# A change to a kernel

A Trainium2 kernel in Tile. Each change is traced through the code before it is run; then its result is given, and at the end why.

## The inputs

From the reference program:

~~~python
kernel_name = 'mk_seq_postln_d2_jaxref_r4_4921a9'
~~~

The reference program's inputs, by name, type and shape:

~~~text
L0_attn_x: float32 [8, 512, 256]
L0_attn_conv_w: float32 [3, 256, 4]
L0_attn_conv_b: float32 [3, 256]
L0_attn_wr_w: float32 [3, 256, 256]
L0_attn_wr_b: float32 [3, 256]
L0_attn_wi_w: float32 [3, 256, 256]
L0_attn_wi_b: float32 [3, 256]
L0_attn_log_a: float32 [3, 256]
L0_attn_wo_w: float32 [3, 256, 256]
L0_attn_norm_w: float32 [3, 256]
L0_attn_norm_out_w: float32 [256]
L0_ffn_Wg: float32 [256, 8]
L0_ffn_W1: float32 [8, 256, 512]
L0_ffn_W2: float32 [8, 512, 256]
L1_attn_Wq: float32 [256, 256]
L1_attn_Wk: float32 [256, 256]
L1_attn_Wv: float32 [256, 256]
L1_attn_rel_table: float32 [511, 16]
L1_attn_gamma: float32 [256]
L1_attn_beta: float32 [256]
L1_ffn_router_w: float32 [256, 16]
L1_ffn_router_b: float32 [16]
L1_ffn_w1: float32 [16, 256, 512]
L1_ffn_b1: float32 [16, 512]
L1_ffn_w2: float32 [16, 512, 256]
L1_ffn_b2: float32 [16, 256]
~~~

## The kernel

This version passes the check below. Parts that the changes do not touch are left out, as marked.

~~~python
import math
from contextlib import ExitStack
import numpy as np
import concourse.bass as bass
import concourse.tile as tile
from concourse import mybir
from concourse.masks import make_identity
F32 = mybir.dt.float32
I32 = mybir.dt.int32
AF = mybir.ActivationFunctionType
ALU = mybir.AluOpType
AX = mybir.AxisListType
PSUM = bass.MemoryType.PSUM
P = 128
B, S, D = 8, 512, 256
T = B * S
NC = T // P
DC = D // P
NL, KCONV = 3, 4
F = 512
FC = F // P
E0, E1, TOPK = 8, 16, 4
CAP = T // E0
H, HD, HP = 16, 16, 32
LN_EPS, RMS_EPS, ATT_EPS = 1e-5, 1e-6, 1e-3
LOG_LO, CUM_LO = math.log(1e-7), -80.0
CB, WRB, WIB, LA, NW, NPAR = 4, 5, 6, 7, 8, 9
def layernorm(nc, pool, dst, src, n, eps, name):
    st = pool.tile([P, n, 6], F32, tag=f"ln_st{n}", name=f"st_{name}")
    mv = pool.tile([P, n, 2], F32, tag=f"ln_mv{n}", name=f"mv_{name}")
    rs = pool.tile([P, n], F32, tag=f"ln_rs{n}", name=f"rs_{name}")
    for c in range(n):
        nc.vector.bn_stats(st[:, c, :], src[:, c, :])
    for c in range(n):
        nc.vector.bn_aggr(mv[:, c, :], st[:, c, :])
    nc.scalar.activation(rs, mv[:, :, 1], AF.Sqrt, bias=eps)
    nc.vector.reciprocal(rs, rs)
    for c in range(n):
        nc.vector.tensor_scalar(
            dst[:, c, :], src[:, c, :], mv[:, c, 0:1], rs[:, c : c + 1],
            ALU.subtract, ALU.mult,
        )
def transpose_tokens(nc, psum, tag, ident, xT, x_tok, group):
    for dc in range(DC):
        ps = psum.tile([P, 4 * P], F32, tag=tag, name=f"tp_{group}_{dc}")
        for j in range(4):
            nc.tensor.transpose(
                ps[:, j * P : (j + 1) * P],
                x_tok[:, group * 4 + j, dc * P : (dc + 1) * P],
                ident,
            )
        dst = xT[:, dc, group * 4 * P : (group + 1) * 4 * P]
        if dc == 0:
            nc.vector.tensor_copy(dst, ps)
        else:
            nc.scalar.copy(dst, ps)
def recurrent_layers(tc, x_tok, xT, ident, eps6, eps5, a):
    nc = tc.nc
    NB = 2
    W = NB * S
    NCH = W // P
    with ExitStack() as ctx:
        wp = ctx.enter_context(tc.tile_pool(name="rw", bufs=1))
        big = ctx.enter_context(tc.tile_pool(name="rbig", bufs=2))
        sm = ctx.enter_context(tc.tile_pool(name="rsm", bufs=2))
        psA = ctx.enter_context(tc.tile_pool(name="rpsA", bufs=2, space=PSUM))
        psB = ctx.enter_context(tc.tile_pool(name="rpsB", bufs=2, space=PSUM))
        psT = ctx.enter_context(tc.tile_pool(name="rpsT", bufs=2, space=PSUM))
        par = wp.tile([P, NL, DC, NPAR], F32, name="par")
# ... lines 70 to 76 left out
        for n in ("wr", "wi", "wo"):
            w[n] = wp.tile([P, NL, DC, D], F32, name=n)
# ... lines 79 to 82 left out
        nwb = wp.tile([P, D], F32, name="nwb")
        nc.scalar.dma_start(nwb, a["nw_last"].partition_broadcast(P))
        nob = wp.tile([P, D], F32, name="nob")
# ... lines 86 to 91 left out
        ones = wp.tile([P, 1], F32, name="ones")
        nc.vector.memset(ones, 1.0)
        hb = wp.tile([P, NL, DC, 2], F32, name="hb")
        nc.vector.tensor_scalar_mul(hb, par[:, :, :, WRB : WIB + 1], 0.5)
        la = par[:, :, :, LA]
        sp = wp.tile([P, NL, DC], F32, name="sp")
        lin = wp.tile([P, NL, DC], F32, name="lin")
# ... lines 99 to 102 left out
        nc.scalar.activation(sp, sp, AF.Ln, bias=ones)
        nc.vector.tensor_add(sp, sp, lin)
        nc.vector.tensor_scalar_max(sp, sp, 1e-30)
        neg4 = wp.tile([P, NL, DC], F32, name="neg4")
        pos4 = wp.tile([P, NL, DC], F32, name="pos4")
        neg8 = wp.tile([P, NL, DC], F32, name="neg8")
        mlim = wp.tile([P, NL, DC], F32, name="mlim")
        clim = wp.tile([P, NL, DC], F32, name="clim")
# ... lines 111 to 116 left out
        for l in range(NL):
            for q in range(T // W):
                tg = f"{l}_{q}"
                xc = big.tile([P, DC, W], F32, tag="xc", name=f"xc_{tg}")
# ... lines 121 to 132 left out
                R = big.tile([P, DC, W], F32, tag="R", name=f"R_{tg}")
                I = big.tile([P, DC, W], F32, tag="I", name=f"I_{tg}")
                for g, (wn, dst) in enumerate((("wr", R), ("wi", I))):
                    for oc in range(DC):
                        ps = psA.tile([P, W], F32, tag="gate", name=f"gate_{tg}_{g}_{oc}")
# ... lines 138 to 149 left out
                Q = big.tile([P, DC, W], F32, tag="Q", name=f"Q_{tg}")
                C = big.tile([P, DC, W], F32, tag="C", name=f"C_{tg}")
                En = big.tile([P, DC, W], F32, tag="E", name=f"E_{tg}")
# ... lines 153 to 177 left out
                for dc in range(DC):
                    for b in range(NB):
                        at = slice(b * S, (b + 1) * S)
                        nc.vector.tensor_tensor_scan(
                            En[:, dc, at], ones.to_broadcast([P, S]), I[:, dc, at],
                            0.0, ALU.mult, ALU.add,
                        )
                nc.gpsimd.tensor_mul(En, En, C)
                Y = big.tile([P, NCH, D], F32, tag="Y", name=f"Y_{tg}")
                ss = sm.tile([P, NCH], F32, tag="ss", name=f"ss_{tg}")
                for c in range(0, NCH, 2):
                    ps = psB.tile([P, 2, D], F32, tag="wo", name=f"wo_{tg}_{c}")
                    for j in range(2):
                        for dc in range(DC):
                            nc.tensor.matmul(
                                ps[:, j, :],
                                En[:, dc, (c + j) * P : (c + j + 1) * P],
# ... lines 195 to 199 left out
                    for j in range(2):
                        junk = sm.tile([P, D], F32, tag="junk", name=f"junk_{tg}_{c}_{j}")
                        nc.scalar.activation(
                            junk, Y[:, c + j, :], AF.Square, accum_out=ss[:, c + j : c + j + 1]
                        )
                nc.scalar.activation(ss, ss, AF.Sqrt, bias=eps6, scale=1.0 / D)
                nc.vector.reciprocal(ss, ss)
                if l < NL - 1:
                    for c in range(NCH):
                        nc.vector.tensor_scalar_mul(Y[:, c, :], Y[:, c, :], ss[:, c : c + 1])
                    for dc in range(DC):
                        for g in range(NCH // 4):
                            ps = psT.tile([P, 512], F32, tag="tp", name=f"tp_{tg}_{dc}_{g}")
                            for j in range(4):
                                nc.tensor.transpose(
                                    ps[:, j * P : (j + 1) * P],
                                    Y[:, 4 * g + j, dc * P : (dc + 1) * P],
                                    ident,
                                )
                            nc.scalar.mul(
                                xT[:, dc, q * W + g * 512 : q * W + (g + 1) * 512],
                                ps, par[:, l, dc, NW : NW + 1],
                            )
                    continue
                ss2 = sm.tile([P, NCH], F32, tag="ss2", name=f"ss2_{tg}")
                for c in range(NCH):
                    nc.vector.scalar_tensor_tensor(
                        Y[:, c, :], Y[:, c, :], ss[:, c : c + 1], nwb, ALU.mult, ALU.mult
                    )
                    junk = sm.tile([P, D], F32, tag="junk", name=f"junk2_{tg}_{c}")
                    nc.scalar.activation(
                        junk, Y[:, c, :], AF.Square, accum_out=ss2[:, c : c + 1]
                    )
                nc.scalar.activation(ss2, ss2, AF.Sqrt, bias=eps6, scale=1.0 / D)
                nc.vector.reciprocal(ss2, ss2)
                for c in range(NCH):
                    nc.vector.scalar_tensor_tensor(
                        Y[:, c, :], Y[:, c, :], ss2[:, c : c + 1], nob, ALU.mult, ALU.mult
                    )
                xs = x_tok[:, q * NCH : (q + 1) * NCH, :]
                nc.gpsimd.tensor_add(xs, xs, Y)
                layernorm(nc, sm, xs, xs, NCH, eps5, tg)
def experts(tc, ctx, pools, x_tok, xT, w1, w2, n, gate, bias=None):
    nc = tc.nc
    wp, hp, psH, psO = pools
    TB = 512
    for e in range(n):
        w1s = wp.tile([P, DC, F], F32, tag="w1", name=f"w1_{e}")
        nc.sync.dma_start(w1s, w1[e].rearrange("(dc p) f -> p dc f", p=P))
        w2s = wp.tile([P, FC, D], F32, tag="w2", name=f"w2_{e}")
        nc.sync.dma_start(w2s, w2[e].rearrange("(fc p) d -> p fc d", p=P))
        for t in range(T // TB):
            hT = hp.tile([P, FC, TB], F32, tag="hT", name=f"hT_{e}_{t}")
            for fc in range(FC):
                ps = psH.tile([P, TB], F32, tag="h", name=f"h_{e}_{t}_{fc}")
                for dc in range(DC):
                    nc.tensor.matmul(
                        ps,
                        w1s[:, dc, fc * P : (fc + 1) * P],
                        xT[:, dc, t * TB : (t + 1) * TB],
                        start=(dc == 0),
                        stop=(dc == DC - 1),
                    )
                if bias is None:
                    nc.scalar.activation(hT[:, fc, :], ps, AF.Gelu)
                else:
                    nc.scalar.activation(
                        hT[:, fc, :], ps, AF.Gelu, bias=bias[:, e * FC + fc : e * FC + fc + 1]
                    )
            for c2 in range(TB // P // 2):
                po = psO.tile([P, 2, D], F32, tag="o", name=f"o_{e}_{t}_{c2}")
                for j in range(2):
                    cl = 2 * c2 + j
                    for fc in range(FC):
                        nc.tensor.matmul(
                            po[:, j, :],
                            hT[:, fc, cl * P : (cl + 1) * P],
                            w2s[:, fc, :],
                            start=(fc == 0),
                            stop=(fc == FC - 1),
                        )
                for j in range(2):
                    c = t * (TB // P) + 2 * c2 + j
                    nc.vector.scalar_tensor_tensor(
                        x_tok[:, c, :], po[:, j, :], gate(e, c), x_tok[:, c, :],
                        ALU.mult, ALU.add,
                    )
def expert_choice_gates(nc, rp, psR, ident, x_tok_T, a, G):
    NS = NC // 2
    wg = rp.tile([P, DC, E0], F32, name="wg")
    nc.sync.dma_start(wg, a["Wg"].rearrange("(dc p) e -> p dc e", p=P))
    blk = rp.tile([P, P], F32, name="blk")
    nc.sync.dma_start(blk, a["c_blk"])
    low = rp.tile([P, P], F32, name="low")
    nc.sync.dma_start(low, a["c_low"])
    lg = psR.tile([P, NC, E0], F32, tag="r", name="lg0")
    for c in range(NC):
        for dc in range(DC):
# ... lines 298 to 301 left out
    ex = rp.tile([P, NC, E0], F32, name="ex0")
    st = rp.tile([P, NC], F32, name="st0")
# ... lines 304 to 308 left out
    pr = rp.tile([P, 2, E0, NS], F32, name="pr0")
# ... lines 310 to 315 left out
    pt_ps = psR.tile([P, 2 * P], F32, tag="r", name="pt_ps")
# ... lines 317 to 320 left out
    pt = rp.tile([P, 2 * P], F32, name="pt")
    nc.vector.tensor_copy(pt, pt_ps)
    thr = rp.tile([P, 1], I32, name="thr")
    nc.vector.memset(thr, 0)
    for bit in range(29, -1, -1):
        cand = rp.tile([P, 1], I32, tag="cand", bufs=2, name=f"cand{bit}")
        nc.vector.tensor_single_scalar(cand, thr, 1 << bit, ALU.bitwise_or)
        hit = rp.tile([P, 2 * P], F32, tag="hit", bufs=2, name=f"hit{bit}")
        cnt = rp.tile([P, 1], F32, tag="cnt", bufs=2, name=f"cnt{bit}")
# ... lines 330 to 332 left out
        tot = psR.tile([P, 1], F32, tag="r", name=f"tot{bit}")
        nc.tensor.matmul(tot, blk, cnt, start=True, stop=True)
        ge = rp.tile([P, 1], I32, tag="ge", bufs=2, name=f"ge{bit}")
# ... lines 336 to 340 left out
    sel = rp.tile([P, 2 * P], F32, name="sel")
    eq = rp.tile([P, 2 * P], F32, name="eq")
    rank = rp.tile([P, 2 * P], F32, name="rank")
    ngt = rp.tile([P, 1], F32, name="ngt")
    left = rp.tile([P, 1], F32, name="left")
    one = rp.tile([P, 1], F32, name="one")
    nc.vector.memset(one, 1.0)
    nc.vector.tensor_scalar(sel, pt, thr_f, None, ALU.is_gt, ALU.add, accum_out=ngt)
# ... lines 349 to 352 left out
    before = psR.tile([P, 1], F32, tag="r", name="before")
    nc.tensor.matmul(before, blk, ngt, start=True, stop=False)
# ... lines 355 to 358 left out
    sl_ps = psR.tile([P, 2 * P], F32, tag="r", name="sl_ps")
# ... lines 360 to 363 left out
    sl = rp.tile([P, 2, E0, NS], F32, name="sl")
    nc.vector.tensor_copy(sl.rearrange("p j e s -> p (j e s)"), sl_ps)
    desc = rp.tile([P, E0, NS], F32, name="desc")
    for e in range(E0):
        nc.vector.memset(desc[:, e, :], float(E0 - e))
    for jh in range(2):
        Sj, Pj, Gj = sl[:, jh], pr[:, jh], G[:, jh]
        def across(op, src, dst):
            nc.vector.tensor_reduce(dst, src.rearrange("p e s -> p s e"), AX.X, op)
        def spread(v):
            return v.unsqueeze(1).to_broadcast([P, E0, NS])
        top = rp.tile([P, NS], F32, tag="top", bufs=2, name=f"top{jh}")
        wgt = rp.tile([P, NS], F32, tag="wgt", bufs=2, name=f"wgt{jh}")
# ... lines 377 to 385 left out
def expert_choice_layer(tc, x_tok, xT, ident, eps5, a):
    nc = tc.nc
    with ExitStack() as ctx:
        rp = ctx.enter_context(tc.tile_pool(name="m0r", bufs=1))
        wp = ctx.enter_context(tc.tile_pool(name="m0w", bufs=2))
        hp = ctx.enter_context(tc.tile_pool(name="m0h", bufs=3))
        sm = ctx.enter_context(tc.tile_pool(name="m0s", bufs=2))
        psR = ctx.enter_context(tc.tile_pool(name="m0psR", bufs=2, space=PSUM))
        psH = ctx.enter_context(tc.tile_pool(name="m0psH", bufs=3, space=PSUM))
        psO = ctx.enter_context(tc.tile_pool(name="m0psO", bufs=3, space=PSUM))
        for g in range(NC // 4):
            transpose_tokens(nc, psH, "h", ident, xT, x_tok, g)
        G = rp.tile([P, 2, E0, NC // 2], F32, name="G0")
        expert_choice_gates(nc, rp, psR, ident, xT, a, G)
        def gate(e, c):
            return G[:, c % 2, e, c // 2 : c // 2 + 1]
        experts(tc, ctx, (wp, hp, psH, psO), x_tok, xT, a["W1"], a["W2"], E0, gate)
# ... lines 403 to 405 left out
def attention_layer(tc, x_tok, xT, ident, eps5, eps3, a):
    nc = tc.nc
    NQ = S // P
    VW = HD + 1
    with ExitStack() as ctx:
        wp = ctx.enter_context(tc.tile_pool(name="aw", bufs=1))
        qk = ctx.enter_context(tc.tile_pool(name="aqk", bufs=2))
        pp = ctx.enter_context(tc.tile_pool(name="ap", bufs=10))
        sm = ctx.enter_context(tc.tile_pool(name="as", bufs=2))
        wq = wp.tile([P, DC, H * HP], F32, name="wq")
        nc.sync.dma_start(wq, a["Wq"].rearrange("(dc p) o -> p dc o", p=P))
        wk = wp.tile([P, DC, H * HP], F32, name="wk")
        nc.sync.dma_start(wk, a["Wk"].rearrange("(dc p) o -> p dc o", p=P))
        wv = wp.tile([P, DC, D], F32, name="wv")
        nc.sync.dma_start(wv, a["Wv"].rearrange("(dc p) o -> p dc o", p=P))
        bt = wp.tile([P, 8, P], F32, name="bt")
        nc.sync.dma_start(bt, a["bt"].rearrange("p (i y) -> p i y", i=8))
        gam = wp.tile([P, D], F32, name="gam")
        nc.sync.dma_start(gam, a["gamma"].partition_broadcast(P))
        bet = wp.tile([P, D], F32, name="bet")
        nc.sync.dma_start(bet, a["beta"].partition_broadcast(P))
        krow = wp.tile([P, 1], F32, name="krow")
        nc.sync.dma_start(krow, a["c_krow"])
        V = wp.tile([P, NC, H, VW], F32, name="V")
        AO = wp.tile([P, NC, D], F32, name="AO")
        nc.gpsimd.memset(V[:, :, :, HD : HD + 1], 1.0)
        with ExitStack() as pre:
            psT = pre.enter_context(tc.tile_pool(name="apsT", bufs=3, space=PSUM))
            psV = pre.enter_context(tc.tile_pool(name="apsV", bufs=3, space=PSUM))
            for g in range(NC // 4):
                transpose_tokens(nc, psT, "t", ident, xT, x_tok, g)
                for c in range(4 * g, 4 * g + 4, 2):
                    ps = psV.tile([P, 2, D], F32, tag="o", name=f"v_{c}")
# ... lines 439 to 447 left out
            for h in range(H):
                bh = sm.tile([P, 7, 8, HD], F32, tag="bh", name=f"bh_{h}")
# ... lines 450 to 453 left out
                ps = psV.tile([P, NQ, B, HD], F32, tag="o", name=f"bv_{h}")
# ... lines 455 to 468 left out
        psA = ctx.enter_context(tc.tile_pool(name="apsA", bufs=3, space=PSUM))
        psB = ctx.enter_context(tc.tile_pool(name="apsB", bufs=3, space=PSUM))
        psO = ctx.enter_context(tc.tile_pool(name="apsO", bufs=1, space=PSUM))
        psM = ctx.enter_context(tc.tile_pool(name="apsM", bufs=1, space=PSUM))
        po = psO.tile([P, S], F32, name="po")
        nc.vector.memset(po, 0.0)
        nmx = [wp.tile([P, NQ, 4, HP], F32, name=f"nmx{i}") for i in range(2)]
# ... lines 476 to 479 left out
        def proj(u, n):
            b, g = units[u]
            wt = (wq, wk)[n]
            ps = psM.tile([P, S], F32, tag="m", name=f"qk_{u}_{n}")
# ... lines 484 to 488 left out
            if n == 0:
                qTs[u] = qk.tile([P, S], F32, tag="qT", name=f"qT_{u}")
                nc.scalar.mul(qTs[u], ps, D ** -0.5)
            else:
                kTs[u] = qk.tile([P, S], F32, tag="kT", bufs=3, name=f"kT_{u}")
                nc.scalar.activation(kTs[u], ps, AF.Identity, bias=krow)
        def scores(u, i):
            qc, pair = i // 2, i % 2
            for h4 in (2 * pair, 2 * pair + 1):
                r = slice(h4 * HP, (h4 + 1) * HP)
                ps = psA.tile([P, S], F32, tag="s", name=f"s_{u}_{i}_{h4}")
                nc.tensor.matmul(
                    ps, qTs[u][r, qc * P : (qc + 1) * P], kTs[u][r, :], start=True, stop=True
                )
                nc.vector.tensor_reduce(
                    nmx[u % 2][:, qc, h4, HD : HD + 1], ps, AX.X, ALU.max, negate=True
                )
        def maxima(u):
            ps = psM.tile([P, S], F32, tag="m", name=f"mx_{u}")
            for qc in range(NQ):
                nc.tensor.transpose(
                    ps[:, qc * P : (qc + 1) * P],
                    nmx[u % 2][:, qc].rearrange("p h r -> p (h r)"), ident,
                )
            qAs[u] = qk.tile([P, S], F32, tag="qA", name=f"qA_{u}")
            nc.vector.tensor_add(qAs[u], qTs[u], ps)
        def expo(u, i):
            kc, pair = i // 2, 1 - i % 2
            for h4 in (2 * pair, 2 * pair + 1):
                r = slice(h4 * HP, (h4 + 1) * HP)
                ps = psB.tile([P, S], F32, tag="t", name=f"t_{u}_{i}_{h4}")
                nc.tensor.matmul(
                    ps, kTs[u][r, kc * P : (kc + 1) * P], qAs[u][r, :], start=True, stop=True
                )
                pes[u, kc, h4] = pp.tile([P, S], F32, tag="pe", name=f"pe_{u}_{kc}_{h4}")
                nc.scalar.activation(pes[u, kc, h4], ps, AF.Exp)
        def weigh(u, kc):
            b, g = units[u]
            for h4 in range(4):
                nc.tensor.matmul(
                    po[h4 * HP : h4 * HP + VW, :], V[:, b * NQ + kc, 4 * g + h4, :],
                    pes.pop((u, kc, h4)), start=(kc == 0), stop=(kc == NQ - 1),
                )
        def finish(u):
            b, g = units[u]
            oT = qk.tile([P, S], F32, tag="oT", name=f"oT_{u}")
            nc.scalar.copy(oT, po)
            ps = psM.tile([P, NQ, 4, HP], F32, tag="m", name=f"ot_{u}")
            for qc in range(NQ):
                nc.tensor.transpose(
                    ps[:, qc].rearrange("p h r -> p (h r)"), oT[:, qc * P : (qc + 1) * P], ident
                )
            den = sm.tile([P, NQ * 4], F32, tag="den", name=f"den_{u}")
            psf = ps.rearrange("p q h r -> p (q h) r")
            nc.vector.reciprocal(den, psf[:, :, HD])
            on = sm.tile([P, NQ, 4, HD], F32, tag="on", name=f"on_{u}")
            nc.vector.tensor_mul(
                on.rearrange("p q h d -> p (q h) d"), psf[:, :, :HD],
                den.unsqueeze(2).to_broadcast([P, NQ * 4, HD]),
            )
            dst = AO[:, b * NQ : (b + 1) * NQ, g * 4 * HD : (g + 1) * 4 * HD]
            nc.gpsimd.tensor_add(dst, dst, on.rearrange("p q h d -> p q (h d)"))
        U = len(units)
        proj(0, 0)
        proj(0, 1)
        for t in range(8 * U + 24):
# ... lines 555 to 568 left out
            if 0 <= v < U and j == 0:
                finish(v)
        for g in range(NC // 8):
            ao = AO[:, g * 8 : (g + 1) * 8, :]
            xs = x_tok[:, g * 8 : (g + 1) * 8, :]
            layernorm(nc, sm, ao, ao, 8, eps3, f"ao_{g}")
            nc.vector.tensor_mul(ao, ao, gam.unsqueeze(1).to_broadcast([P, 8, D]))
            nc.gpsimd.tensor_add(xs, xs, bet.unsqueeze(1).to_broadcast([P, 8, D]))
            nc.vector.tensor_add(xs, xs, ao)
            layernorm(nc, sm, xs, xs, 8, eps5, f"ax_{g}")
def token_choice_gates(nc, rp, psR, xT, a, C):
    wr = rp.tile([P, DC, E1], F32, name="wr1")
    nc.sync.dma_start(wr, a["router_w"].rearrange("(dc p) e -> p dc e", p=P))
    rb = rp.tile([P, E1], F32, name="rb1")
    nc.sync.dma_start(rb, a["router_b"].partition_broadcast(P))
    lg = psR.tile([P, NC, E1], F32, tag="r", name="lg1")
    for c in range(NC):
        for dc in range(DC):
            nc.tensor.matmul(
                lg[:, c, :], xT[:, dc, c * P : (c + 1) * P], wr[:, dc, :],
                start=(dc == 0), stop=(dc == DC - 1),
            )
    pr = rp.tile([P, NC, E1], F32, name="pr1")
    st = rp.tile([P, NC], F32, name="st1")
    def spread(v):
        return v.unsqueeze(2).to_broadcast([P, NC, E1])
    nc.vector.tensor_add(pr, lg, rb.unsqueeze(1).to_broadcast([P, NC, E1]))
    nc.vector.reduce_max(st, pr, AX.X)
    nc.vector.tensor_sub(pr, pr, spread(st))
    nc.scalar.activation(pr, pr, AF.Exp)
    nc.vector.reduce_sum(st, pr, AX.X)
    nc.vector.reciprocal(st, st)
    nc.vector.tensor_mul(pr, pr, spread(st))
    desc = rp.tile([P, E1], F32, name="desc1")
    for e in range(E1):
        nc.vector.memset(desc[:, e : e + 1], float(E1 - e))
    rest = rp.tile([P, NC, E1], F32, name="rest1")
    hot = rp.tile([P, NC, E1], F32, name="hot1")
    nc.vector.tensor_copy(rest, pr)
    for k in range(TOPK):
        nc.vector.reduce_max(st, rest, AX.X)
        nc.vector.tensor_tensor(hot, rest, spread(st), ALU.is_equal)
        nc.vector.tensor_mul(hot, hot, desc.unsqueeze(1).to_broadcast([P, NC, E1]))
        nc.vector.reduce_max(st, hot, AX.X)
        nc.vector.tensor_tensor(hot, hot, spread(st), ALU.is_equal)
        nc.vector.scalar_tensor_tensor(rest, hot, -4.0, rest, ALU.mult, ALU.add)
    nc.vector.scalar_tensor_tensor(pr, rest, 0.0, pr, ALU.is_lt, ALU.mult)
    nc.vector.reduce_sum(st, pr, AX.X)
    nc.vector.reciprocal(st, st)
    nc.vector.tensor_mul(C, pr, spread(st))
def token_choice_layer(tc, x_tok, xT, ident, eps5, a, out):
    nc = tc.nc
    with ExitStack() as ctx:
        rp = ctx.enter_context(tc.tile_pool(name="m1r", bufs=1))
        wp = ctx.enter_context(tc.tile_pool(name="m1w", bufs=2))
        hp = ctx.enter_context(tc.tile_pool(name="m1h", bufs=3))
        sm = ctx.enter_context(tc.tile_pool(name="m1s", bufs=2))
        psR = ctx.enter_context(tc.tile_pool(name="m1psR", bufs=2, space=PSUM))
        psH = ctx.enter_context(tc.tile_pool(name="m1psH", bufs=3, space=PSUM))
        psO = ctx.enter_context(tc.tile_pool(name="m1psO", bufs=3, space=PSUM))
        b1 = rp.tile([P, E1 * FC], F32, name="b1")
        nc.sync.dma_start(b1, a["b1"])
        b2 = rp.tile([E1, D], F32, name="b2")
        nc.sync.dma_start(b2, a["b2"])
        for g in range(NC // 4):
            transpose_tokens(nc, psH, "h", ident, xT, x_tok, g)
        C = rp.tile([P, NC, E1], F32, name="C1")
        token_choice_gates(nc, rp, psR, xT, a, C)
        for g in range(NC // 4):
            ps = psR.tile([E1, 4 * P], F32, tag="r", name=f"ct_ps{g}")
            for j in range(4):
                nc.tensor.transpose(ps[:, j * P : (j + 1) * P], C[:, 4 * g + j, :], ident)
            ct = rp.tile([E1, 4 * P], F32, tag="ct", bufs=2, name=f"ct_{g}")
            nc.vector.tensor_copy(ct, ps)
            for c2 in range(2):
                po = psO.tile([P, 2, D], F32, tag="o", name=f"b2_{g}_{c2}")
                for j in range(2):
                    r = (2 * c2 + j) * P
                    nc.tensor.matmul(po[:, j, :], ct[:, r : r + P], b2, start=True, stop=True)
                c = 4 * g + 2 * c2
                nc.vector.tensor_add(x_tok[:, c : c + 2, :], x_tok[:, c : c + 2, :], po)
        def gate(e, c):
            return C[:, c, e : e + 1]
        experts(tc, ctx, (wp, hp, psH, psO), x_tok, xT, a["w1"], a["w2"], E1, gate, b1)
        for g in range(NC // 4):
            xs = x_tok[:, g * 4 : (g + 1) * 4, :]
            layernorm(nc, sm, xs, xs, 4, eps5, f"m1_{g}")
            nc.sync.dma_start(
                out[g * 4 * P : (g + 1) * 4 * P, :].rearrange("(c p) d -> p c d", p=P), xs
            )
def block(tc, a, out, stages=4):
    nc = tc.nc
    with tc.tile_pool(name="const", bufs=1) as cp:
        ident = cp.tile([P, P], F32, name="ident")
        make_identity(nc, ident)
        eps = {}
        for n, v in (("eps5", LN_EPS), ("eps6", RMS_EPS), ("eps3", ATT_EPS)):
            eps[n] = cp.tile([P, 1], F32, name=n)
            nc.vector.memset(eps[n], v)
        x_tok = cp.tile([P, NC, D], F32, name="x_tok")
        xT = cp.tile([P, DC, T], F32, name="xT")
        recurrent_layers(tc, x_tok, xT, ident, eps["eps6"], eps["eps5"], a)
        if stages > 1:
            expert_choice_layer(tc, x_tok, xT, ident, eps["eps5"], a)
        if stages > 2:
            attention_layer(tc, x_tok, xT, ident, eps["eps5"], eps["eps3"], a)
        if stages > 3:
            token_choice_layer(tc, x_tok, xT, ident, eps["eps5"], a, out)
        else:
            nc.sync.dma_start(out.rearrange("(c p) d -> p c d", p=P), x_tok)
def layouts(i):
    con = np.ascontiguousarray
    i = {k: np.asarray(v) for k, v in i.items()}
    m = {}
    x = i["L0_attn_x"].reshape(T, D)
    m["x"], m["xT"] = con(x), con(x.T)
    chan = lambda v: v.reshape(NL, DC, P, -1).transpose(2, 0, 1, 3)
    m["par"] = con(np.concatenate(
        [chan(i["L0_attn_" + n]) for n in ("conv_w", "conv_b", "wr_b", "wi_b", "log_a", "norm_w")],
        axis=3,
    ))
    for n in ("wr", "wi", "wo"):
        m[n] = con(i[f"L0_attn_{n}_w"].transpose(0, 2, 1))
    m["nw_last"], m["nw_out"] = con(i["L0_attn_norm_w"][NL - 1]), i["L0_attn_norm_out_w"]
    m["Wg"], m["W1"], m["W2"] = i["L0_ffn_Wg"], i["L0_ffn_W1"], i["L0_ffn_W2"]
    for n in ("Wq", "Wk"):
        w = np.zeros((D, H, HP), i["L1_attn_" + n].dtype)
        w[:, :, :HD] = i["L1_attn_" + n].reshape(D, H, HD)
        m[n] = w.reshape(D, H * HP)
    m["Wv"], m["gamma"], m["beta"] = i["L1_attn_Wv"], i["L1_attn_gamma"], i["L1_attn_beta"]
    tab = i["L1_attn_rel_table"]
    row = 8 * np.arange(P)[None, None, :] + 7 + np.arange(8)[:, None, None] - np.arange(8)[None, :, None]
    m["bt"] = con(tab[np.minimum(row, tab.shape[0] - 1)].transpose(0, 3, 1, 2).reshape(P, 8 * P))
    m["router_w"], m["router_b"] = i["L1_ffn_router_w"], i["L1_ffn_router_b"]
    m["w1"], m["w2"] = i["L1_ffn_w1"], i["L1_ffn_w2"]
    m["b1"] = con(i["L1_ffn_b1"].reshape(E1 * FC, P).T)
    m["b2"] = i["L1_ffn_b2"]
    p = np.arange(P)
    same = (p[:, None] // 16) == (p[None, :] // 16)
    m["c_krow"] = (p % HP == HD).astype(np.float32).reshape(P, 1)
    m["c_blk"] = same.astype(np.float32)
    m["c_low"] = (same & (p[:, None] < p[None, :])).astype(np.float32)
    return m
def kernel(**inputs):
    import concourse.bacc as bacc
    from concourse.bass_utils import run_bass_kernel_spmd
    nc = bacc.Bacc("TRN2", target_bir_lowering=False, num_devices=1)
    arrays, aps = {}, {}
    for name, v in layouts(inputs).items():
        arrays[f"in_{name}"] = np.ascontiguousarray(v)
        aps[name] = nc.dram_tensor(
            f"in_{name}", v.shape, mybir.dt.from_np(v.dtype), kind="ExternalInput"
        ).ap()
    out = nc.dram_tensor("out", (T, D), F32, kind="ExternalOutput").ap()
    with tile.TileContext(nc) as tc:
        block(tc, aps, out)
    r = run_bass_kernel_spmd(nc, [arrays], core_ids=[0])
    return r.results[0]["out"].reshape(B, S, D)
~~~

## The check

Each version is built for the chip and then run in the instruction-level simulator with its race detector on. The run must end, and the outputs must be finite and agree with the reference within bounds. A version can fail by a data race, a semaphore race, a deadlock, NaN or inf, wrong values, a read of memory that it has not written, or a refusal by the build. The simulator fills memory that was never written with NaN and refuses most reads of bytes that still belong to an earlier tile. Tile gives a tile its slot at its first write; tiles of one tag take their slots in the order in which the code first writes them, while other ready work may be reordered; a deadlock over slots is found when the kernel is built.

## Change 1, to the kernel above

~~~diff
--- before.py
+++ after.py
@@ -24,7 +24,11 @@
 H, HD, HP = 16, 16, 32
 LN_EPS, RMS_EPS, ATT_EPS = 1e-5, 1e-6, 1e-3
 LOG_LO, CUM_LO = math.log(1e-7), -80.0
-CB, WRB, WIB, LA, NW, NPAR = 4, 5, 6, 7, 8, 9
+CB, WRB, WIB, LA, NRM, NPAR = 4, 5, 6, 7, 8, 9
+RW = D + E1 + 4
+NT1 = (T * TOPK + E1 * (P - 1)) // P
+NW = 3
+WPK = DC * F + FC * D + FC + 4
 def layernorm(nc, pool, dst, src, n, eps, name):
     st = pool.tile([P, n, 6], F32, tag=f"ln_st{n}", name=f"st_{name}")
     mv = pool.tile([P, n, 2], F32, tag=f"ln_mv{n}", name=f"mv_{name}")
@@ -218,7 +222,7 @@
                                 )
                             nc.scalar.mul(
                                 xT[:, dc, q * W + g * 512 : q * W + (g + 1) * 512],
-                                ps, par[:, l, dc, NW : NW + 1],
+                                ps, par[:, l, dc, NRM : NRM + 1],
                             )
                     continue
                 ss2 = sm.tile([P, NCH], F32, tag="ss2", name=f"ss2_{tg}")
@@ -576,85 +580,270 @@
             nc.gpsimd.tensor_add(xs, xs, bet.unsqueeze(1).to_broadcast([P, 8, D]))
             nc.vector.tensor_add(xs, xs, ao)
             layernorm(nc, sm, xs, xs, 8, eps5, f"ax_{g}")
-def token_choice_gates(nc, rp, psR, xT, a, C):
-    wr = rp.tile([P, DC, E1], F32, name="wr1")
-    nc.sync.dma_start(wr, a["router_w"].rearrange("(dc p) e -> p dc e", p=P))
-    rb = rp.tile([P, E1], F32, name="rb1")
-    nc.sync.dma_start(rb, a["router_b"].partition_broadcast(P))
-    lg = psR.tile([P, NC, E1], F32, tag="r", name="lg1")
-    for c in range(NC):
-        for dc in range(DC):
-            nc.tensor.matmul(
-                lg[:, c, :], xT[:, dc, c * P : (c + 1) * P], wr[:, dc, :],
-                start=(dc == 0), stop=(dc == DC - 1),
-            )
-    pr = rp.tile([P, NC, E1], F32, name="pr1")
-    st = rp.tile([P, NC], F32, name="st1")
-    def spread(v):
-        return v.unsqueeze(2).to_broadcast([P, NC, E1])
-    nc.vector.tensor_add(pr, lg, rb.unsqueeze(1).to_broadcast([P, NC, E1]))
-    nc.vector.reduce_max(st, pr, AX.X)
-    nc.vector.tensor_sub(pr, pr, spread(st))
-    nc.scalar.activation(pr, pr, AF.Exp)
-    nc.vector.reduce_sum(st, pr, AX.X)
-    nc.vector.reciprocal(st, st)
-    nc.vector.tensor_mul(pr, pr, spread(st))
-    desc = rp.tile([P, E1], F32, name="desc1")
-    for e in range(E1):
-        nc.vector.memset(desc[:, e : e + 1], float(E1 - e))
-    rest = rp.tile([P, NC, E1], F32, name="rest1")
-    hot = rp.tile([P, NC, E1], F32, name="hot1")
-    nc.vector.tensor_copy(rest, pr)
-    for k in range(TOPK):
-        nc.vector.reduce_max(st, rest, AX.X)
-        nc.vector.tensor_tensor(hot, rest, spread(st), ALU.is_equal)
-        nc.vector.tensor_mul(hot, hot, desc.unsqueeze(1).to_broadcast([P, NC, E1]))
-        nc.vector.reduce_max(st, hot, AX.X)
-        nc.vector.tensor_tensor(hot, hot, spread(st), ALU.is_equal)
-        nc.vector.scalar_tensor_tensor(rest, hot, -4.0, rest, ALU.mult, ALU.add)
-    nc.vector.scalar_tensor_tensor(pr, rest, 0.0, pr, ALU.is_lt, ALU.mult)
-    nc.vector.reduce_sum(st, pr, AX.X)
-    nc.vector.reciprocal(st, st)
-    nc.vector.tensor_mul(C, pr, spread(st))
-def token_choice_layer(tc, x_tok, xT, ident, eps5, a, out):
+def token_choice_layer(tc, x_ext, xT, ident, eps5, a, out):
     nc = tc.nc
+    G = 8
+    x_tok = x_ext[:, :, :D]
     with ExitStack() as ctx:
         rp = ctx.enter_context(tc.tile_pool(name="m1r", bufs=1))
-        wp = ctx.enter_context(tc.tile_pool(name="m1w", bufs=2))
+        gp = ctx.enter_context(tc.tile_pool(name="m1g", bufs=2))
         hp = ctx.enter_context(tc.tile_pool(name="m1h", bufs=3))
         sm = ctx.enter_context(tc.tile_pool(name="m1s", bufs=2))
-        psR = ctx.enter_context(tc.tile_pool(name="m1psR", bufs=2, space=PSUM))
+        psX = ctx.enter_context(tc.tile_pool(name="m1psX", bufs=2, space=PSUM))
         psH = ctx.enter_context(tc.tile_pool(name="m1psH", bufs=3, space=PSUM))
         psO = ctx.enter_context(tc.tile_pool(name="m1psO", bufs=3, space=PSUM))
-        b1 = rp.tile([P, E1 * FC], F32, name="b1")
-        nc.sync.dma_start(b1, a["b1"])
+        dram = ctx.enter_context(tc.tile_pool(name="m1d", bufs=1, space=bass.MemoryType.DRAM))
+        rows = dram.tile([E1 * T, RW], F32, name="rows1")
+        acc = [dram.tile([T + P, D], F32, name=f"acc{i}") for i in range(2)]
+        wr = rp.tile([P, DC, E1], F32, name="wr1")
+        nc.sync.dma_start(wr, a["router_w"].rearrange("(dc p) e -> p dc e", p=P))
+        rb = rp.tile([P, E1], F32, name="rb1")
+        nc.sync.dma_start(rb, a["router_b"].partition_broadcast(P))
         b2 = rp.tile([E1, D], F32, name="b2")
         nc.sync.dma_start(b2, a["b2"])
+        tri = rp.tile([P, P], F32, name="tri")
+        nc.sync.dma_start(tri, a["c_tri"])
+        iot = rp.tile([P, E1], F32, name="iot")
+        nc.sync.dma_start(iot, a["c_iota"].partition_broadcast(P))
+        off = rp.tile([P, E1], F32, name="off")
+        nc.vector.tensor_scalar_mul(off, iot, float(T))
+        ones = rp.tile([P, P], F32, name="ones1")
+        nc.vector.memset(ones, 1.0)
+        zero = rp.tile([P, D], F32, name="zero1")
+        nc.vector.memset(zero, 0.0)
+        for c in range(NC + 1):
+            nc.sync.dma_start(acc[1][c * P : (c + 1) * P, :], zero)
+        nc.sync.dma_start(acc[0][T : T + P, :], zero)
+        nc.gpsimd.memset(x_ext[:, :, D + E1 :], 0.0)
+        ids = x_ext[:, :, D + E1 : D + E1 + 1].bitcast(I32)
+        nc.gpsimd.iota(ids, pattern=[[P, NC], [0, 1]], base=0, channel_multiplier=1)
+        run = rp.tile([P, G + 1, E1], F32, name="run")
+        nc.vector.memset(run[:, 0, :], 0.0)
+        scat = []
+        for g in range(NC // G):
+            cs = slice(g * G, (g + 1) * G)
+            for h in range(G // 4):
+                transpose_tokens(nc, psH, "h", ident, xT, x_tok, g * G // 4 + h)
+            lg = psX.tile([P, G, E1], F32, tag="x", name=f"lg1_{g}")
+            for j in range(G):
+                c = g * G + j
+                for dc in range(DC):
+                    nc.tensor.matmul(
+                        lg[:, j, :], xT[:, dc, c * P : (c + 1) * P], wr[:, dc, :],
+                        start=(dc == 0), stop=(dc == DC - 1),
+                    )
+            pr = gp.tile([P, G, E1], F32, tag="pr", name=f"pr1_{g}")
+            st = gp.tile([P, G], F32, tag="st", name=f"st1_{g}")
+            def spread(v):
+                return v.unsqueeze(2).to_broadcast([P, G, E1])
+            nc.vector.tensor_add(pr, lg, rb.unsqueeze(1).to_broadcast([P, G, E1]))
+            nc.vector.reduce_max(st, pr, AX.X)
+            nc.vector.tensor_sub(pr, pr, spread(st))
+            nc.scalar.activation(pr, pr, AF.Exp)
+            nc.vector.reduce_sum(st, pr, AX.X)
+            nc.vector.reciprocal(st, st)
+            nc.vector.tensor_mul(pr, pr, spread(st))
+            m8 = gp.tile([P, G, 8], F32, tag="m8", name=f"m8_{g}")
+            i8 = gp.tile([P, G, 8], mybir.dt.uint32, tag="i8", name=f"i8_{g}")
+            for j in range(G):
+                nc.vector.max(m8[:, j, :], pr[:, j, :])
+                nc.vector.max_index(i8[:, j, :], m8[:, j, :], pr[:, j, :])
+            fi = gp.tile([P, G, TOPK], F32, tag="fi", name=f"fi_{g}")
+            nc.vector.tensor_copy(fi, i8[:, :, :TOPK])
+            hot = gp.tile([P, G * TOPK, E1], F32, tag="hot", name=f"hot_{g}")
+            nc.vector.tensor_tensor(
+                hot, iot.unsqueeze(1).to_broadcast([P, G * TOPK, E1]),
+                fi.rearrange("p g k -> p (g k)").unsqueeze(2).to_broadcast([P, G * TOPK, E1]),
+                ALU.is_equal,
+            )
+            M = gp.tile([P, G, E1], F32, tag="M", name=f"M_{g}")
+            nc.vector.tensor_reduce(
+                M, hot.rearrange("p (g k) e -> p g e k", k=TOPK), AX.X, ALU.add
+            )
+            C = x_ext[:, cs, D : D + E1]
+            nc.vector.tensor_mul(pr, pr, M)
+            nc.vector.reduce_sum(st, m8[:, :, :TOPK], AX.X)
+            nc.vector.reciprocal(st, st)
+            nc.vector.tensor_mul(C, pr, spread(st))
+            for j in range(G):
+                nc.vector.tensor_add(run[:, j + 1, :], run[:, j, :], M[:, j, :])
+            rk = psX.tile([P, G, E1], F32, tag="x", name=f"rk_{g}")
+            nc.tensor.matmul(rk, tri, M, start=True, stop=False)
+            nc.tensor.matmul(rk, ones, run[:, :G, :], start=False, stop=True)
+            nc.vector.tensor_add(pr, rk, off.unsqueeze(1).to_broadcast([P, G, E1]))
+            nc.vector.tensor_copy(run[:, 0, :], run[:, G, :])
+            nc.vector.tensor_mul(
+                hot.rearrange("p (g k) e -> p g k e", k=TOPK),
+                hot.rearrange("p (g k) e -> p g k e", k=TOPK),
+                pr.unsqueeze(2).to_broadcast([P, G, TOPK, E1]),
+            )
+            nc.vector.reduce_sum(fi.rearrange("p g k -> p (g k)"), hot, AX.X)
+            slot = gp.tile([P, G, TOPK], I32, tag="slot", name=f"slot_{g}")
+            nc.vector.tensor_copy(slot, fi)
+            for j in range(G):
+                for k in range(TOPK):
+                    ins = nc.gpsimd.indirect_dma_start(
+                        out=rows[:, :],
+                        out_offset=bass.IndirectOffsetOnAxis(ap=slot[:, j, k : k + 1], axis=0),
+                        in_=x_ext[:, g * G + j, :], in_offset=None,
+                        bounds_check=E1 * T - 1, oob_is_err=False,
+                    )
+                    scat.append(ins)
+            for h in range(G // 4):
+                ps = psX.tile([E1, 4 * P], F32, tag="x", name=f"ct_ps{g}_{h}")
+                for j in range(4):
+                    nc.tensor.transpose(ps[:, j * P : (j + 1) * P], C[:, 4 * h + j, :], ident)
+                ct = gp.tile([E1, 4 * P], F32, tag="ct", name=f"ct_{g}_{h}")
+                nc.vector.tensor_copy(ct, ps)
+                xb = gp.tile([P, 4, D], F32, tag="xb", name=f"xb_{g}_{h}")
+                for c2 in range(2):
+                    po = psO.tile([P, 2, D], F32, tag="o", name=f"b2_{g}_{h}_{c2}")
+                    for j in range(2):
+                        r = (2 * c2 + j) * P
+                        nc.tensor.matmul(po[:, j, :], ct[:, r : r + P], b2, start=True, stop=True)
+                    c = g * G + 4 * h + 2 * c2
+                    nc.vector.tensor_add(xb[:, 2 * c2 : 2 * c2 + 2, :], x_tok[:, c : c + 2, :], po)
+                c = g * G + 4 * h
+                nc.sync.dma_start(
+                    acc[0][c * P : (c + 4) * P, :].rearrange("(c p) d -> p c d", p=P), xb
+                )
+        nps = psX.tile([P, E1], F32, tag="x", name="n_ps")
+        nc.tensor.matmul(nps, ones, run[:, 0, :], start=True, stop=True)
+        n = rp.tile([P, E1], F32, name="n1")
+        nc.vector.tensor_copy(n, nps)
+        nb_i = rp.tile([P, E1], I32, name="nb_i")
+        nc.vector.tensor_scalar_add(nb_i, n, float(P - 1))
+        nc.vector.tensor_single_scalar(nb_i, nb_i, 7, ALU.logical_shift_right)
+        nb = rp.tile([P, E1], F32, name="nb")
+        nc.vector.tensor_copy(nb, nb_i)
+        cum = rp.tile([P, E1], F32, name="cum")
+        nc.vector.tensor_tensor_scan(cum, ones[:, :E1], nb, 0.0, ALU.mult, ALU.add)
+        tno = rp.tile([P, NT1], F32, name="tno")
+        nc.sync.dma_start(tno, a["c_tile"].partition_broadcast(P))
+        pno = rp.tile([P, 1], F32, name="pno")
+        nc.sync.dma_start(pno, a["c_part"])
+        def by_t(v):
+            return v.unsqueeze(1).to_broadcast([P, NT1, E1])
+        def by_e(v):
+            return v.unsqueeze(2).to_broadcast([P, NT1, E1])
+        big = rp.tile([P, NT1, E1], F32, name="big1")
+        et = rp.tile([P, NT1], F32, name="et")
+        blk = rp.tile([P, NT1], F32, name="blk1")
+        left = rp.tile([P, NT1], F32, name="left1")
+        nc.vector.tensor_tensor(big, by_t(cum), by_e(tno), ALU.is_le)
+        nc.vector.reduce_sum(et, big, AX.X)
+        nc.vector.tensor_mul(big, big, by_t(nb))
+        nc.vector.reduce_sum(blk, big, AX.X)
+        nc.vector.tensor_sub(blk, tno, blk)
+        nc.vector.tensor_tensor(big, by_t(iot), by_e(et), ALU.is_equal)
+        nc.vector.tensor_mul(big, big, by_t(n))
+        nc.vector.reduce_sum(left, big, AX.X)
+        nc.vector.scalar_tensor_tensor(left, blk, -float(P), left, ALU.mult, ALU.add)
+        val = rp.tile([P, NT1], I32, name="val")
+        nc.vector.tensor_scalar(val, left, pno, None, ALU.is_gt)
+        nc.vector.tensor_scalar_min(et, et, float(E1 - 1))
+        tab = rp.tile([P, NT1, 4], I32, name="tab")
+        nc.vector.memset(tab, 1)
+        nc.vector.tensor_scalar_mul(blk, blk, float(P))
+        nc.vector.scalar_tensor_tensor(tab[:, :, 0], et, float(T), blk, ALU.mult, ALU.add)
+        nc.vector.tensor_scalar_mul(tab[:, :, 1], et, float(P))
+        nc.vector.tensor_tensor(
+            tab[:, NW:, 2], et[:, NW:], et[:, : NT1 - NW], ALU.not_equal
+        )
+        idx = rp.tile([P, NT1], I32, name="idx")
+        nc.vector.tensor_scalar(idx, tno, 0.0, pno, ALU.mult, ALU.add)
+        nc.vector.tensor_scalar_add(idx, idx, float(T))
+        ws = [rp.tile([P, WPK], F32, name=f"ws{i}") for i in range(NW)]
+        xgs, regs, hTs = {}, {}, {}
+        def load(t):
+            base, wrow, new = (
+                nc.values_load_multi_w_load_instructions(
+                    tab[0:1, t, n : n + 1], engines=[mybir.EngineType.SP], min_val=0, max_val=hi,
+                    skip_runtime_bounds_check_because="clamped where the table is made",
+                )[1][0]
+                for n, hi in enumerate((E1 * T - P, E1 * P - P, 1))
+            )
+            xg = hp.tile([P, RW], F32, tag="xg", bufs=4, name=f"xg_{t}")
+            nc.sync.dma_start(xg, rows[bass.ds(base, P), :])
+            nc.sync.dma_start(
+                ws[t % NW], a["w_pack"].rearrange("e p f -> (e p) f")[bass.ds(wrow, P), :],
+                cond=new,
+            )
+            xgs[t] = xg
+        def turn(t):
+            xg = xgs[t]
+            ps = psX.tile([P, DC, P], F32, tag="x", name=f"xp_{t}")
+            for dc in range(DC):
+                nc.tensor.transpose(ps[:, dc, :], xg[:, dc * P : (dc + 1) * P], ident)
+            xq = hp.tile([P, DC, P], F32, tag="xq", name=f"xq_{t}")
+            nc.vector.tensor_copy(xq, ps)
+            xgs[t] = (xg, xq)
+        def first(t):
+            xg, xq = xgs[t]
+            w = ws[t % NW]
+            ps = psH.tile([P, FC, P], F32, tag="h", name=f"h_{t}")
+            hT = hp.tile([P, FC, P], F32, tag="hT", name=f"hT_{t}")
+            for fc in range(FC):
+                for dc in range(DC):
+                    o = dc * F + fc * P
+                    nc.tensor.matmul(
+                        ps[:, fc, :], w[:, o : o + P], xq[:, dc, :],
+                        start=(dc == 0), stop=(dc == DC - 1),
+                    )
+                o = DC * F + FC * D + fc
+                nc.scalar.activation(hT[:, fc, :], ps[:, fc, :], AF.Gelu, bias=w[:, o : o + 1])
+            hTs[t] = hT
+        def second(t):
+            xg, _ = xgs.pop(t)
+            hT = hTs.pop(t)
+            w = ws[t % NW]
+            ps = psO.tile([P, D], F32, tag="o", name=f"o_{t}")
+            for fc in range(FC):
+                o = DC * F + fc * D
+                nc.tensor.matmul(
+                    ps, hT[:, fc, :], w[:, o : o + D], start=(fc == 0), stop=(fc == FC - 1)
+                )
+            gt = sm.tile([P, 1], F32, tag="gt", bufs=4, name=f"gt_{t}")
+            junk = sm.tile([P, E1], F32, tag="junk", name=f"junk_{t}")
+            nc.vector.scalar_tensor_tensor(
+                junk, iot, et[:, t : t + 1], xg[:, D : D + E1], ALU.is_equal, ALU.mult,
+                accum_out=gt,
+            )
+            nc.vector.copy_predicated(
+                idx[:, t : t + 1], val[:, t : t + 1],
+                xg[:, D + E1 : D + E1 + 1].bitcast(I32),
+            )
+            y = hp.tile([P, D], F32, tag="y", bufs=4, name=f"y_{t}")
+            nc.vector.tensor_scalar_mul(y, ps, gt)
+            nc.gpsimd.indirect_dma_start(
+                out=acc[t % 2][:, :],
+                out_offset=bass.IndirectOffsetOnAxis(ap=idx[:, t : t + 1], axis=0),
+                in_=y, in_offset=None, compute_op=ALU.add,
+            )
+        for t in range(3):
+            load(t)
+        turn(0)
+        for t in range(NT1 + 1):
+            if t < NT1:
+                first(t)
+            if t + 1 < NT1:
+                turn(t + 1)
+            if t > 0:
+                second(t - 1)
+                if t + 2 < NT1:
+                    load(t + 2)
         for g in range(NC // 4):
-            transpose_tokens(nc, psH, "h", ident, xT, x_tok, g)
-        C = rp.tile([P, NC, E1], F32, name="C1")
-        token_choice_gates(nc, rp, psR, xT, a, C)
-        for g in range(NC // 4):
-            ps = psR.tile([E1, 4 * P], F32, tag="r", name=f"ct_ps{g}")
-            for j in range(4):
-                nc.tensor.transpose(ps[:, j * P : (j + 1) * P], C[:, 4 * g + j, :], ident)
-            ct = rp.tile([E1, 4 * P], F32, tag="ct", bufs=2, name=f"ct_{g}")
-            nc.vector.tensor_copy(ct, ps)
-            for c2 in range(2):
-                po = psO.tile([P, 2, D], F32, tag="o", name=f"b2_{g}_{c2}")
-                for j in range(2):
-                    r = (2 * c2 + j) * P
-                    nc.tensor.matmul(po[:, j, :], ct[:, r : r + P], b2, start=True, stop=True)
-                c = 4 * g + 2 * c2
-                nc.vector.tensor_add(x_tok[:, c : c + 2, :], x_tok[:, c : c + 2, :], po)
-        def gate(e, c):
-            return C[:, c, e : e + 1]
-        experts(tc, ctx, (wp, hp, psH, psO), x_tok, xT, a["w1"], a["w2"], E1, gate, b1)
-        for g in range(NC // 4):
-            xs = x_tok[:, g * 4 : (g + 1) * 4, :]
-            layernorm(nc, sm, xs, xs, 4, eps5, f"m1_{g}")
+            ys = []
+            for i in range(2):
+                yt = hp.tile([P, 4, D], F32, tag=f"f{i}", name=f"f{i}_{g}")
+                nc.sync.dma_start(
+                    yt, acc[i][g * 4 * P : (g + 1) * 4 * P, :].rearrange("(c p) d -> p c d", p=P)
+                )
+                ys.append(yt)
+            nc.gpsimd.tensor_add(ys[0], ys[0], ys[1])
+            layernorm(nc, sm, ys[0], ys[0], 4, eps5, f"m1_{g}")
             nc.sync.dma_start(
-                out[g * 4 * P : (g + 1) * 4 * P, :].rearrange("(c p) d -> p c d", p=P), xs
+                out[g * 4 * P : (g + 1) * 4 * P, :].rearrange("(c p) d -> p c d", p=P), ys[0]
             )
 def block(tc, a, out, stages=4):
     nc = tc.nc
@@ -665,7 +854,8 @@
         for n, v in (("eps5", LN_EPS), ("eps6", RMS_EPS), ("eps3", ATT_EPS)):
             eps[n] = cp.tile([P, 1], F32, name=n)
             nc.vector.memset(eps[n], v)
-        x_tok = cp.tile([P, NC, D], F32, name="x_tok")
+        x_ext = cp.tile([P, NC, RW], F32, name="x_ext")
+        x_tok = x_ext[:, :, :D]
         xT = cp.tile([P, DC, T], F32, name="xT")
         recurrent_layers(tc, x_tok, xT, ident, eps["eps6"], eps["eps5"], a)
         if stages > 1:
@@ -673,7 +863,7 @@
         if stages > 2:
             attention_layer(tc, x_tok, xT, ident, eps["eps5"], eps["eps3"], a)
         if stages > 3:
-            token_choice_layer(tc, x_tok, xT, ident, eps["eps5"], a, out)
+            token_choice_layer(tc, x_ext, xT, ident, eps["eps5"], a, out)
         else:
             nc.sync.dma_start(out.rearrange("(c p) d -> p c d", p=P), x_tok)
 def layouts(i):
@@ -700,11 +890,19 @@
     row = 8 * np.arange(P)[None, None, :] + 7 + np.arange(8)[:, None, None] - np.arange(8)[None, :, None]
     m["bt"] = con(tab[np.minimum(row, tab.shape[0] - 1)].transpose(0, 3, 1, 2).reshape(P, 8 * P))
     m["router_w"], m["router_b"] = i["L1_ffn_router_w"], i["L1_ffn_router_b"]
-    m["w1"], m["w2"] = i["L1_ffn_w1"], i["L1_ffn_w2"]
-    m["b1"] = con(i["L1_ffn_b1"].reshape(E1 * FC, P).T)
+    m["w_pack"] = con(np.concatenate([
+        i["L1_ffn_w1"].reshape(E1, DC, P, F).transpose(0, 2, 1, 3).reshape(E1, P, DC * F),
+        i["L1_ffn_w2"].reshape(E1, FC, P, D).transpose(0, 2, 1, 3).reshape(E1, P, FC * D),
+        i["L1_ffn_b1"].reshape(E1, FC, P).transpose(0, 2, 1),
+        np.zeros((E1, P, 4), i["L1_ffn_b1"].dtype),
+    ], axis=2))
     m["b2"] = i["L1_ffn_b2"]
     p = np.arange(P)
     same = (p[:, None] // 16) == (p[None, :] // 16)
+    m["c_tri"] = (p[:, None] < p[None, :]).astype(np.float32)
+    m["c_iota"] = np.arange(E1, dtype=np.float32)
+    m["c_tile"] = np.arange(NT1, dtype=np.float32)
+    m["c_part"] = p.astype(np.float32).reshape(P, 1)
     m["c_krow"] = (p % HP == HD).astype(np.float32).reshape(P, 1)
     m["c_blk"] = same.astype(np.float32)
     m["c_low"] = (same & (p[:, None] < p[None, :])).astype(np.float32)
~~~

### Trace

1. The diff, hunk by hunk.
- Constants: `NW` becomes `NRM` for the par column, and `RW` = 276, `NT1` = 143, `NW` = 3, `WPK` = 2056 are added.
- The `xT` scaling reads `par[..., NRM : NRM + 1]`.
- `token_choice_layer` is rewritten. Routing runs in groups of 8 chunks, token rows are scattered into a DRAM tile `rows` [65536, 276], 143 expert tiles run with three weight buffers `ws`, and results are scatter-added into `acc[0]` and `acc[1]` [4224, 256]. PSUM tags are "x" (2), "h" (3) and "o" (3).
- `block`: `x_tok` becomes a view of `x_ext` [P, 32, 276].
- `layouts`: `w_pack`, `c_tri`, `c_iota`, `c_tile` and `c_part` are added, and `w1`, `w2` and `b1` go.

2. Names. `NRM` = 8 keeps the old column. The printed users of `a["w1"]`, `a["w2"]` and `a["b1"]` were all in the removed block; the capital `W1` and `W2` remain. Inside `load`, `for n, hi in` is local to the generator, so the tile `n` is not disturbed.

3. Space. `x_ext` takes 32·276·4 = 35328 bytes against 32768, a growth of 2560.
- The printed recurrent tiles are 114688 (seven tags twice), 21024 of `rw`, 2752 of `rsm` and 68704 of constants, 207168 in all against about 212,800. Lines 121 to 132 and others are left out, so the total cannot be formed.
- The new layer needs three `ws` of 8224, `big1` of 9152 and its other pools, below the limit.
- PSUM is 2 + 3 + 3 = 8 banks, and the widest tile is 2 KiB.

4. Do ranks and slots come out right? `tri[k,i]` is 1 for k < i, so the first matmul into `rk` counts earlier partitions. The second, with `start=False`, adds `ones` times `run[:, :G, :]`, the earlier chunks. `run[:, 0, :]` is replaced only after that matmul in code order, and Tile orders the write after the read. `off` is e·4096, so a slot is e·4096 + rank, at most 65535 and exact in fp32. At g = 0, `run[:, 0, :]` is memset; at g = 3 the last copy leaves per-partition totals, which `n_ps` sums. The routing gives unique slots.

5. Do `lg` groups in one bank spoil each other? Each `lg[:, j, :]` finishes its two matmuls before the next `start=True`. The Trainium skill's PSUM page states that such a start clears bits, not data, so finished columns stay.

6. Table limits. Sum of ceil(n/128) is at most 143. A tile past the total has `et` = 16, so `left` is 0 − blk·128, at most 0, and `val` is 0 everywhere. After the clamp, `base` is 15·4096 + blk·128 with blk at most 15, below 65408. A real tile has blk at most 31, giving 65408 at most. `wrow` is at most 1920. All three values stay within their `hi`.

7. Does `cond=new` leave wrong weights? `tab[:, NW:, 2]` compares `et[t]` with `et[t-3]`, and buffer t % 3 holds what t − 3 needed; the first three entries are 1 from the memset. `load(t + 2)` writes `ws[(t-1) % 3]` after `second(t - 1)` in code order. At t = 1, `load(3)` follows `second(0)`; the last load is 142 at t = 140, after `second(139)`. The buffers agree.

8. Slots. `xg` has 4 buffers and at most three are live (t, t+1, t+2 around `second(t-1)`). `xq` and `hT` have 3 with at most two live. `gt` and `y` have 4 and are freed by the multiply or the scatter. No cycle shows.

9. Who writes each element of `x_ext` before the scatter? Columns 0–255 hold tokens, 256–271 come from `nc.vector.tensor_mul(C, pr, spread(st))`, and 272–275 from the memset, with `iota` over 272. `iota` gives 128c + p, the row of `acc`. All 276 are written in the group before its scatters.

10. Who writes `rows`? Only the 128 scatters, each of 128 rows: 16384 rows of 65536, slots e·4096 to e·4096 + n_e − 1. No fill of `rows` exists; the `zero` loop covers `acc[1]` and `acc[0][T : T + P, :]` only. The reader is `nc.sync.dma_start(xg, rows[bass.ds(base, P), :])`, always 128 full rows. With n_e = 1000, for instance, blk 7 reads ranks 896 to 1023, and 1000 to 1023 were never written.

11. Could no tail occur? A tail is avoided only if each n_e is a multiple of 128, and then the total is 128 tiles and tiles 128 to 142 still run, reading rows of expert 15 from blk 0. Those are written only while blk·128 < n_15. Otherwise tails exist. For unwritten reads to vanish everything would have to be aligned and n_15 at least 1920. Ordinary router counts do not do this, so the read of unwritten rows is practically certain.

12. Is the garbage kept away from the results? `val` is 0 on those partitions, so `copy_predicated` leaves `idx` at T + p, and the additions go to dump rows that the final loop does not read. In `first`, a bad token is a column of the moving operand, and in `second` a column of the stationary one, so it stays in its row there.

13. Before that stands `nc.tensor.transpose(ps[:, dc, :], xg[:, ...], ident)`. The TensorE page of the Trainium skill describes it as `in.T @ identity`; if evaluated as products, a NaN row times 0 spreads into every column, valid tokens included. If transpose mode only moves data, NaN stays in its column but still passes through `Gelu`, `gt`, `y` and the accumulate. The Trainium skill does not say which for NaN. Masking comes after the read in any case.

14. Remaining places. Each accumulate DMA names unique rows, as one tile is one expert plus distinct dump rows. Successive accumulates into one `acc` are ordered by Tile through the tile. `copy_predicated` moves ids below 4096. The final loads read only rows below T, all initialised.

15. Forecast. One fault stands out: `load` reads rows of `rows` that no scatter wrote, on nearly any input and every schedule. The first such trip is at the partial tile of expert 0, or a later one. NaN on the way would be its consequence. The version most likely fails as a read of unwritten memory; a pass needs the check to tolerate NaN confined to masked rows, closed by `copy_predicated` into `idx`.

Verdict before the run: it reads memory that it has not written, or goes out of bounds (chance of passing: 27 in 100).

### Result

The version produced NaN or inf.

~~~text
NonfiniteError: rows1_11128 has 25668 nan elements, 72.65625%
~~~

## Trying a fix

Steps 10 and 11 found this. The load into `xg` takes 128·276 = 35328 elements of `rows1`; 25668 of them are 93·276, which is 72.65625%, so 93 rows of the tile are unscattered tail. A repair must initialise `rows` before the scatters.

~~~diff
--- before.py
+++ after.py
@@ -610,9 +610,13 @@
         ones = rp.tile([P, P], F32, name="ones1")
         nc.vector.memset(ones, 1.0)
-        zero = rp.tile([P, D], F32, name="zero1")
+        zero = rp.tile([P, 8 * RW], F32, name="zero1")
         nc.vector.memset(zero, 0.0)
         for c in range(NC + 1):
-            nc.sync.dma_start(acc[1][c * P : (c + 1) * P, :], zero)
-        nc.sync.dma_start(acc[0][T : T + P, :], zero)
+            nc.sync.dma_start(acc[1][c * P : (c + 1) * P, :], zero[:, :D])
+        nc.sync.dma_start(acc[0][T : T + P, :], zero[:, :D])
+        for i in range(E1 * T // (8 * P)):
+            nc.sync.dma_start(
+                rows[i * 8 * P : (i + 1) * 8 * P, :].rearrange("(p k) d -> p (k d)", p=P), zero
+            )
         nc.gpsimd.memset(x_ext[:, :, D + E1 :], 0.0)
         ids = x_ext[:, :, D + E1 : D + E1 + 1].bitcast(I32)
~~~

The 64 fills of 1024 rows cover all 65536 rows, and Tile orders the overlapping scatters after them. Tail rows then carry zeros, hence a zero gate and finite values, and still go to the dump rows. `zero` grows to 8832 bytes, which the layer has room for. The remaining risk is a fault after the first load, in the conditional weight loads or the accumulating scatters, that the NaN stop hid. Chance of passing: 77 in 100.

The patched version passed the check.

The run confirms that initialising `rows` before the scatters ends the fault; the patched version was not run on a chip. The patch cures it: every 128-row load now finds written bytes. It gives up the sparse write, since 65536 rows are filled although 16384 are then overwritten, and each scatter is ordered behind overlapping fills. The fill need not come before the scatters, as the try says it must: padding only each expert's tail, once `n` is known, would also do, with the blocks past the total also covered, if it is ordered before the loads.

## Why change 1 failed

The rule comes from the check as stated: memory that was never written holds NaN, so every byte that a load takes needs a writer ordered before it. Before the change there was no such buffer. `experts` took its tokens from `xT` in `TB` columns, and `transpose_tokens` had filled all of `xT`, whatever the router chose.

On a chip, finite leftovers would end in dump rows. Whether a leftover NaN would spread to valid tokens through `nc.tensor.transpose` was not run and stays open, so the harm there is unclear.

The trace in hindsight. The forecast named the right fault. Step 15 and the verdict expected a report of an unwritten read, and the run reported NaN. Steps 10 and 11 decided it, and they hold. The result also answers the condition that step 15 set for a pass: the check does not tolerate NaN confined to rows that are masked later, since it stops at the buffer before the masking of step 12 can count. The spread through the transpose in step 13 stays open, because the first run stopped earlier and in the patched version the tail rows are zeros. Step 3 left the space total unformed because of left-out lines; both versions were built and run, so the space sufficed, also with the larger `zero`. The pass also bears out steps 4 to 8 and 14 for the inputs of the check: slots, weight reloads and accumulates gave values within bounds.

To carry over. When a change scatters a data-dependent number of rows into each region of a fresh DRAM tile and reads it back in fixed 128-row blocks, check who writes the tail of each partial block and the blocks past the total before the read; a mask applied after the load does not make those bytes written.
